# Attention output projection for the first six batches moved to a three-product split float32r matmul, with its split operands, their storage and their synchronisation

A Trainium2 kernel in raw Bass, reviewed for correctness before it was run.

## The reference

~~~python
import numpy as np
import jax
import jax.numpy as jnp
def _softmax(x, axis=-1):
    return jax.nn.softmax(x, axis=axis)
def _gelu(x):
    return jax.nn.gelu(x, approximate=True)
def _silu(x):
    return jax.nn.silu(x)
def _sigmoid(x):
    return jax.nn.sigmoid(x)
def _layernorm(x, axis=-1, eps=1e-05):
    m = jnp.mean(x, axis=axis, keepdims=True)
    v = jnp.var(x, axis=axis, keepdims=True)
    return (x - m) / jnp.sqrt(v + eps)
def _scatter_add(tgt, idx, src, axis=0):
    return tgt.at[idx].add(src)
def _segment_sum(src, seg, n):
    return jax.ops.segment_sum(src, seg, n)
kernel_name = 'mk_xattn_ffn_d1_seqx_r4_c909bc'
def setup_inputs(seed: int=0):
    np.random.seed(seed)
    _w = jnp.asarray
    def _rec_inputs():
        import jax
        import jax.numpy as jnp
        _rk = jax.random.key(seed)
        x = 7.22e-05 + 1 * jax.random.normal(jax.random.fold_in(_rk, 1), (8, 256, 512), jnp.float32)
        _lenS = 256 - jax.random.randint(jax.random.fold_in(_rk, 7), (8,), 0, max(1, 256 // 4) + 1, jnp.int32)
        _lenS2 = 256 - jax.random.randint(jax.random.fold_in(_rk, 8), (8,), 0, max(1, 256 // 4) + 1, jnp.int32)
        _ctx_2048P = jax.random.normal(jax.random.fold_in(_rk, 11), (8, 16, 512), jnp.float32)
        _ctx_2048c = jax.random.dirichlet(jax.random.fold_in(_rk, 511), 0.3 * jnp.ones((16,), jnp.float32), (8, 256))
        _ctx_2048t = jnp.einsum('bsk,bkd->bsd', _ctx_2048c, _ctx_2048P)
        _ctx_2048t = _ctx_2048t * jax.lax.rsqrt(jnp.mean(jnp.square(_ctx_2048t)) + 1e-12) * 0.953939
        ctx_2048 = 4.13588e-05 + 0.999923 * (_ctx_2048t + 0.3 * jax.random.normal(jax.random.fold_in(_rk, 611), (8, 256, 512), jnp.float32))
        return (x, ctx_2048)
    x, ctx_2048 = _rec_inputs()
    def _L0_xattn_setup():
        import jax, jax.numpy as jnp
        import numpy as np
        N_HEADS = 16
        K_CH = 256 // N_HEADS
        SCALE = 1.0 / np.sqrt(K_CH)
        key = jax.random.key(seed)
        ks = jax.random.split(key, 10)
        B, C, T = (4, 256, 512)
        Cout = 256
        xavier = lambda k, o, i: jax.random.uniform(k, (o, i), jnp.float32, -1.0, 1.0) * np.sqrt(6.0 / (o + i))
        return {'x': jax.random.normal(ks[0], (B, C, T), jnp.float32), 'c': jax.random.normal(ks[1], (B, C, T), jnp.float32), 'Wq': xavier(ks[2], C, C), 'bq': jnp.zeros((C,), jnp.float32), 'Wk': xavier(ks[3], C, C), 'bk': jnp.zeros((C,), jnp.float32), 'Wv': xavier(ks[4], C, C), 'bv': jnp.zeros((C,), jnp.float32), 'Wo': xavier(ks[5], Cout, C), 'bo': jnp.zeros((Cout,), jnp.float32)}
    _L0_xattn_all = _L0_xattn_setup()
    _L0_xattn_in = {k: v for k, v in _L0_xattn_all.items() if k in ('Wq', 'bq', 'Wk', 'bk', 'Wv', 'bv', 'Wo', 'bo')}
    del _L0_xattn_all
    def _L0_ffn_setup():
        import jax, jax.numpy as jnp
        import numpy as np
        B, S, D = (4, 512, 512)
        E, F, K = (8, 256, 2)
        SF = 256
        EPS = 1e-06
        def _rmsnorm(x, w, eps=EPS):
            var = jnp.mean(x * x, axis=-1, keepdims=True)
            return x * jax.lax.rsqrt(var + eps) * w
        key = jax.random.key(seed)
        ks = jax.random.split(key, 9)
        g = lambda k, shape, scale: jax.random.normal(k, shape, jnp.float32) * scale
        return {'x': g(ks[0], (B, S, D), 1.0), 'rms_weight': jnp.ones((D,), jnp.float32), 'router_w': g(ks[1], (D, E), 0.02), 'w_gate': g(ks[2], (E, D, F), 0.02), 'w_up': g(ks[3], (E, D, F), 0.02), 'w_down': g(ks[4], (E, F, D), 0.02), 'sw_gate': g(ks[5], (D, SF), 0.02), 'sw_up': g(ks[6], (D, SF), 0.02), 'sw_down': g(ks[7], (SF, D), 0.02)}
    _L0_ffn_all = _L0_ffn_setup()
    _L0_ffn_in = {k: v for k, v in _L0_ffn_all.items() if k in ('rms_weight', 'router_w', 'w_gate', 'w_up', 'w_down', 'sw_gate', 'sw_up', 'sw_down')}
    del _L0_ffn_all
    return {'x': x, 'ctx_2048': ctx_2048, 'L0_xattn_Wq': _L0_xattn_in['Wq'], 'L0_xattn_bq': _L0_xattn_in['bq'], 'L0_xattn_Wk': _L0_xattn_in['Wk'], 'L0_xattn_bk': _L0_xattn_in['bk'], 'L0_xattn_Wv': _L0_xattn_in['Wv'], 'L0_xattn_bv': _L0_xattn_in['bv'], 'L0_xattn_Wo': _L0_xattn_in['Wo'], 'L0_xattn_bo': _L0_xattn_in['bo'], 'L0_ffn_rms_weight': _L0_ffn_in['rms_weight'], 'L0_ffn_router_w': _L0_ffn_in['router_w'], 'L0_ffn_w_gate': _L0_ffn_in['w_gate'], 'L0_ffn_w_up': _L0_ffn_in['w_up'], 'L0_ffn_w_down': _L0_ffn_in['w_down'], 'L0_ffn_sw_gate': _L0_ffn_in['sw_gate'], 'L0_ffn_sw_up': _L0_ffn_in['sw_up'], 'L0_ffn_sw_down': _L0_ffn_in['sw_down']}
def reference(x, ctx_2048, L0_xattn_Wq, L0_xattn_bq, L0_xattn_Wk, L0_xattn_bk, L0_xattn_Wv, L0_xattn_bv, L0_xattn_Wo, L0_xattn_bo, L0_ffn_rms_weight, L0_ffn_router_w, L0_ffn_w_gate, L0_ffn_w_up, L0_ffn_w_down, L0_ffn_sw_gate, L0_ffn_sw_up, L0_ffn_sw_down):
    import jax
    import jax.numpy as jnp
    def _L0_xattn_ref(x, c, Wq, bq, Wk, bk, Wv, bv, Wo, bo):
        import jax, jax.numpy as jnp
        import numpy as np
        N_HEADS = 16
        K_CH = 256 // N_HEADS
        SCALE = 1.0 / np.sqrt(K_CH)
        B, C, T = x.shape
        H, K = (N_HEADS, K_CH)
        q = jnp.einsum('oc,bct->bot', Wq, x) + bq[None, :, None]
        k = jnp.einsum('oc,bct->bot', Wk, c) + bk[None, :, None]
        v = jnp.einsum('oc,bct->bot', Wv, c) + bv[None, :, None]
        q = q.reshape(B, H, K, T)
        k = k.reshape(B, H, K, -1)
        v = v.reshape(B, H, K, -1)
        scores = jnp.einsum('bhkt,bhks->bhts', q, k) * SCALE
        p = jax.nn.softmax(scores, axis=-1)
        out = jnp.einsum('bhts,bhks->bhkt', p, v)
        out = out.reshape(B, H * K, T)
        return jnp.einsum('oc,bct->bot', Wo, out) + bo[None, :, None]
    def _L0_ffn_ref(x, rms_weight, router_w, w_gate, w_up, w_down, sw_gate, sw_up, sw_down):
        import jax, jax.numpy as jnp
        import numpy as np
        B, S, D = (4, 512, 512)
        E, F, K = (8, 256, 2)
        SF = 256
        EPS = 1e-06
        def _rmsnorm(x, w, eps=EPS):
            var = jnp.mean(x * x, axis=-1, keepdims=True)
            return x * jax.lax.rsqrt(var + eps) * w
        b, s, d = x.shape
        e = router_w.shape[1]
        h = _rmsnorm(x, rms_weight)
        ht = h.reshape(-1, d)
        t = ht.shape[0]
        logits = ht @ router_w
        probs = jax.nn.softmax(logits, axis=-1)
        topv, topi = jax.lax.top_k(probs, K)
        topv = topv / jnp.sum(topv, axis=-1, keepdims=True)
        w_dense = jnp.zeros((t, e), ht.dtype).at[jnp.arange(t)[:, None], topi].set(topv)
        g = jnp.einsum('td,edf->tef', ht, w_gate)
        u = jnp.einsum('td,edf->tef', ht, w_up)
        eo = jnp.einsum('tef,efd->ted', jax.nn.silu(g) * u, w_down)
        moe = jnp.einsum('te,ted->td', w_dense, eo)
        sh = jax.nn.silu(ht @ sw_gate) * (ht @ sw_up) @ sw_down
        return (moe + sh).reshape(b, s, d)
    x = x + _L0_xattn_ref(_layernorm(x, axis=-1), ctx_2048, L0_xattn_Wq, L0_xattn_bq, L0_xattn_Wk, L0_xattn_bk, L0_xattn_Wv, L0_xattn_bv, L0_xattn_Wo, L0_xattn_bo)
    x = x + _L0_ffn_ref(_layernorm(x, axis=-1), L0_ffn_rms_weight, L0_ffn_router_w, L0_ffn_w_gate, L0_ffn_w_up, L0_ffn_w_down, L0_ffn_sw_gate, L0_ffn_sw_up, L0_ffn_sw_down)
    return x
_drawn_inputs = setup_inputs
def setup_inputs(seed=0):
    import zlib
    import numpy as np
    out = dict(_drawn_inputs(seed))
    spreads = {'L0_xattn_bq': (0.0, 0.1),
     'L0_xattn_bk': (0.0, 0.8),
     'L0_xattn_bv': (0.0, 0.1),
     'L0_xattn_bo': (0.0, 0.1),
     'L0_ffn_rms_weight': (1.0, 0.6)}
    factors = {}
    for name, (base, spread) in spreads.items():
        noise = np.random.default_rng([zlib.crc32(name.encode()), seed]).standard_normal(out[name].shape)
        drawn = base * np.exp(spread * noise) if base else spread * noise
        out[name] = jnp.asarray(drawn.astype(out[name].dtype))
    for name, factor in factors.items():
        out[name] = (out[name] * factor).astype(out[name].dtype)
    return out
~~~

## The kernel before

This version passed the check below.

Parts that the change does not touch are left out, as marked.

~~~python
from contextlib import ExitStack
import concourse.bass as bass
from concourse import mybir
ALU = mybir.AluOpType
ACT = mybir.ActivationFunctionType
BF16 = mybir.dt.bfloat16
F32 = mybir.dt.float32
F32R = mybir.dt.float32r
I32 = mybir.dt.int32
AX_X = mybir.AxisListType.X
P = 128
B, C, T = 8, 256, 512
KCH = 16
SCALE = float(KCH) ** -0.5
HALVES = 2 * B
HH = 8
CT = C // P
TT = T // P
GH = 4
UNITS = HH * TT
STEPS = UNITS // GH
NEWTON = 3
GROUPS2 = HH // GH
HALF_UNITS = UNITS // GROUPS2
FILL = 384
MAXBUF = 3
STBUF = 3
TILES = 2
PAIRS = HH // TILES
HALFP = P // TILES
PARTS = 2
PRODUCTS = 3
SROWS = KCH * PRODUCTS
FIRST = 3
NBUF = 4
LN_EPS, RMS_EPS = 1e-5, 1e-6
E, F, D = 8, 256, T
FT, DT = F // P, D // P
NTILE = B * C // P
TOPK = 2
BLOCKS = NTILE * TOPK + E - 1
GT = 4
GROUPS = NTILE // GT
STORED = 8
YCUT = 2
DY = D // YCUT
def xattn_ffn_kernel(nc, x, ctxt, wqkv_t, wo_t, bias_cols, rms_w, router_t, gate_up, down,
# ... lines 48 to 50 left out
    parts_dram = nc.dram_tensor("parts_dram", [NBUF, 2, PARTS, P, T], F32, kind="Internal").ap()
    den_dram = nc.dram_tensor("den_dram", [HH, T], F32, kind="Internal").ap()
    rec_dram = nc.dram_tensor("rec_dram", [HH, T], F32, kind="Internal").ap()
    num_dram = nc.dram_tensor("num_dram", [HH // GH, GH, KCH, T], F32, kind="Internal").ap()
    h_rows = nc.dram_tensor("h_rows", [NTILE * P + P, D], F32, kind="Internal").ap()
    out_t = [out[0:NTILE * P, :].rearrange("(n p) t -> n p t", p=P) for out in outs]
    rows_dram = nc.dram_tensor("rows_dram", [NBUF, PARTS, HH * TT, P], F32, kind="Internal").ap()
    with ExitStack() as outer:
        def sem(name):
            return outer.enter_context(nc.semaphore(name))
        def sb(name, shape, dt=F32, stack=outer):
            return stack.enter_context(nc.sbuf_tensor(name, shape, dt))
        x_sb = sb("x_sb", [P, B * CT, T])
        ident = sb("ident", [P, P])
        zeros = sb("zeros", [P, D])
        stats = sb("stats", [P, B * CT, 6])
        mv = sb("mv", [P, B * CT, 2])
        rstd = sb("rstd", [P, B * CT])
        rs_a = sb("rs_a", [P, B * CT])
        rs_b = sb("rs_b", [P, B * CT])
        rs_c = sb("rs_c", [P, B * CT])
        rstd2 = sb("rstd2", [P, B * CT])
        with ExitStack() as same_place:
            pv_raw = sb("pv_raw", [P, 2, HH // GH, T], F32, same_place)
        act_parts = sb("act_parts", [P, 2 * HH // GH * T], F32R)
        attn = sb("attn", [P, 2, CT, T])
        recip = sb("recip", [P, T])
        den = sb("den", [P, HH * T // P])
        bo_all = sb("bo_all", [P, CT])
        bias = sb("bias", [P, 4, CT])
        bqk, bo_col, bv_col = bias[:, 0:2, :], bias[:, 2, :], bias[:, 3, :]
        w_o = sb("w_o", [P, CT, C])
        warm = sb("warm", [P, 1])
        with ExitStack() as same_place:
            sh_gu = sb("sh_gu", [P, DT, 2 * F], F32, same_place)
        c_high = sb("c_high", [P, 2, CT, T], F32R)
        with ExitStack() as same_place:
            sh_dn = sb("sh_dn", [P, FT, D], F32, same_place)
        xn_high = sb("xn_high", [P, CT, T], F32R)
        w_rt = sb("w_rt", [P, DT, E])
        rms_bc = sb("rms_bc", [P, D])
        front_loaded = sem("front_loaded")
        shared_loaded = sem("shared_loaded")
        with ExitStack() as same_place:
            rows_or_down = sb("rows_or_down", [P, NTILE * D], F32, same_place)
        stacks = sb("stacks", [P, NTILE * D], F32R)
        with ExitStack() as same_place:
            early = sb("early", [P, NTILE * D], F32, same_place)
        down_high = sb("down_high", [P, NTILE * D], F32R)
        front_ps = outer.enter_context(nc.psum_tensor("front_ps", [P, 3, T], F32))
        tr_ps = front_ps[:, 0:2, :]
# ... lines 102 to 104 left out
        ht_high = stacks[:, :].rearrange("p (g a t) -> p g a t", a=DT, t=GT * P)
        ht_low = down_high[:, :].rearrange("p (g a t) -> p g a t", a=DT, t=GT * P)
        sh_high_ready = sem("sh_high_ready")
        sh_split = sem("sh_split")
# ... lines 109 to 115 left out
        lg_ready = sem("lg_ready")
        attn_ctx = ExitStack()
        def asb(name, shape, dt=F32):
            return sb(name, shape, dt, attn_ctx)
        def aps(name, shape, dt=F32):
            return attn_ctx.enter_context(nc.psum_tensor(name, shape, dt))
        STACK = PAIRS * T
        taken = {"early": 0}
        def piece(size):
            low = taken["early"]
            taken["early"] = low + size
            return early[:, low:low + size]
        def stack(name, i):
            if i < 2:
                low = STACK * (i + 2 * (name == "k_stack"))
                return stacks[:, low:low + STACK].rearrange("p (h t) -> p h t", t=T)
            return asb(f"{name}{i}", [P, PAIRS, T], F32R)
        with ExitStack() as same_place:
            w_t = sb("w_t", [P, 3, CT, C], F32, same_place)
        w_parts = asb("w_parts", [P, 2 * 3 * CT * C], F32R)
        w_low, w_high = (w_parts[:, 3 * CT * C * i:3 * CT * C * (i + 1)].rearrange("p (i o c) -> p i o c", i=3, c=C) for i in range(2))
        sh_gu_high = w_parts[:, 0:DT * 2 * F].rearrange("p (a f) -> p a f", a=DT)
        sh_gu_low = c_high[:, :, :, :].rearrange("p i o t -> p (i o t)").rearrange("p (a f) -> p a f", a=DT)
        q_stack = [stack("q_stack", i) for i in range(NBUF)]
        k_stack = [stack("k_stack", i) for i in range(NBUF)]
        c_sb = piece(2 * CT * T).rearrange("p (i o t) -> p i o t", i=2, t=T)
        xn = piece(CT * T).rearrange("p (o t) -> p o t", t=T)
        c_low = down_high[:, 0:2 * CT * T].rearrange("p (i o t) -> p i o t", i=2, t=T)
        xn_low = down_high[:, 2 * CT * T:3 * CT * T].rearrange("p (o t) -> p o t", t=T)
        qk32 = piece(2 * T).rearrange("p (i t) -> p i t", t=T)
        parts = piece(2 * PARTS * T).bitcast(F32R).rearrange("p (i s t) -> p i s t", i=2, t=T)
        v_t = [piece(TT * HH * 32).rearrange("p (s h k) -> p s h k", s=TT, k=32) for i in range(2)]
        v_t += [asb(f"v_t{i}", [P, TT, HH, 32]) for i in range(2, NBUF)]
        probs = asb("probs", [P, 2, 4, T])
        negmax = asb("negmax", [P, 2, HH * TT])
        nm_parts = asb("nm_parts", [HH * TT, PARTS, P], F32R)
        smax_ps = front_ps
        st_ps = aps("st_ps", [P, STBUF, T])
        pv_ps = aps("pv_ps", [P, T])
        proj_ps = aps("proj_ps", [P, T])
        ident_ready = sem("ident_ready")
        v_ones = sem("v_ones")
        w_loaded = sem("w_loaded")
        wv_loaded = sem("wv_loaded")
        wo_loaded = sem("wo_loaded")
        b_loaded = sem("b_loaded")
        c_loaded = [sem(f"c_loaded{i}") for i in range(2)]
        x_loaded = [sem(f"x_loaded{b}") for b in range(B)]
        bo_ready = sem("bo_ready")
        var_ready = sem("var_ready")
        warmed = sem("warmed")
        dve_step = sem("dve_step")
        xn_ready = sem("xn_ready")
        scale_ready = sem("scale_ready")
        w_high_ready = sem("w_high_ready")
        w_split = sem("w_split")
        c_high_ready = sem("c_high_ready")
        c_split = sem("c_split")
        xn_high_ready = sem("xn_high_ready")
        xn_split = sem("xn_split")
        qk_ready = sem("qk_ready")
        qk32_ready = sem("qk32_ready")
        high_ready = sem("high_ready")
        low_ready = sem("low_ready")
        parts_written = [sem(f"parts_written{i}") for i in range(2)]
        stack_loaded = [sem(f"stack_loaded{i}") for i in range(NBUF)]
        v_ready = sem("v_ready")
        vt_copied = sem("vt_copied")
        s_ready = sem("s_ready")
        max_done = sem("max_done")
        nm_turned = sem("nm_turned")
        nm_high = sem("nm_high")
        ones_set = sem("ones_set")
        ones_loaded = sem("ones_loaded")
        nm_parts_ready = sem("nm_parts_ready")
        rows_written = sem("rows_written")
        first_loaded = sem("first_loaded")
        rows_loaded = [sem(f"rows_loaded{i}") for i in range(NBUF)]
# ... lines 194 to 205 left out
        num_loaded = sem("num_loaded")
        attn_ready = sem("attn_ready")
        y_ready = sem("y_ready")
        stats_ready = sem("stats_ready")
        x1_ready = sem("x1_ready")
        KQ_UNITS = (2, 6)
        FIRST_UNITS = (2, 4, 8, 10)
        AHEAD = 4
        def turn_unit(s):
            return 16 if s == 0 else 12
        def late_units(s):
            return (10, 14) if s == 0 else (18, 26)
        def value_batch(s):
            return s // 2 + 1 if s % 2 == 0 and s // 2 + 1 < B else None
        def maxima_until(s, u):
            pairs = u // TILES + 1
            if s == 0:
                ahead = min(UNITS + AHEAD + 4 * pairs, UNITS + AHEAD + 4 + 3 * pairs, UNITS + AHEAD + 12 + 2 * pairs)
            elif s < 3:
                ahead = min(80 + 36 * (s - 1) + 3 * pairs, 84 + 36 * (s - 1) + 2 * pairs)
            else:
                ahead = UNITS * (s + 2) - 8 + 2 * pairs
            return min(ahead, UNITS * HALVES)
        def turns(n):
            return n + 2
        def values_before(s):
            return 2 * min((s - 1) // 2 + 2, B) if s > 0 else 2
        def outputs_before(s):
            return max((s - 2) // 2, 0)
        X1_START = CT + 1
        ATTN_START = 1
        LAST = CT * (B - 1)
        EARLY = LAST - CT
        count = {"step": 0, "var": 0}
        def out_batch(s):
            return (s - 3) // 2 if s % 2 == 1 and s >= 3 else None
        def smax_bank(i):
            return smax_ps[:, i % MAXBUF, :]
# ... lines 244 to 255 left out
        def num_in(sp, n):
            sp.wait_ge(num_written, 16 * GH * (n + 1))
            if n >= 4:
                sp.wait_ge(x1_ready, X1_START + CT * (n // 2 - 1))
            sp.dma_start(attn[:, n // 2 % 2, n % 2, :],
                         num_dram.rearrange("g j k t -> (g j k) t")).then_inc(num_loaded, 16)
        def rec_out(sp, n):
            sp.wait_ge(den_inverted, n + 1)
            sp.wait_ge(attn_ready, ATTN_START + n)
            sp.dma_start(rec_dram.rearrange("h (q r) -> (h q) r", r=HH * T // P), den[:, :]
                         ).then_inc(rec_written, 16)
        def rec_in(sp, n):
            sp.wait_ge(rec_written, 16 * (n + 1))
            sp.dma_start(recip[:, :], rec_dram.rearrange("h (o t) -> h o t", o=1).broadcast_to([HH, KCH, T])
                         ).then_inc(rec_loaded, 16)
        def project_out(pe, b, o, kt, bank):
            if kt == 0 and o == 0:
                pe.wait_ge(attn_ready, ATTN_START + 2 * (b + 1))
                pe.wait_ge(vt_copied, values_before(2 * b + 3))
                pe.wait_ge(nm_parts_ready, turns(min(2 * b + 4, HALVES - 1)))
            if kt == 0 and (b > 0 or o > 0):
                pe.wait_ge(x1_ready, X1_START + 2 * b + o)
            mm = nc.tensor.matmul(bank, w_o[:, kt, o * P:(o + 1) * P], attn[:, b % 2, kt, :],
                                  start=(kt == 0), stop=(kt == CT - 1))
            if kt == CT - 1:
                mm.then_inc(y_ready, 1)
        def chained(dve, ins):
            count["step"] += 1
            ins.then_inc(dve_step, 1)
            dve.wait_ge(dve_step, count["step"])
        def row_stats(dve, lo, hi):
            for b in range(lo // CT, hi // CT):
                dve.wait_ge(x_loaded[b], 16)
                for t in range(CT * b, CT * (b + 1)):
                    last = nc.vector.bn_stats(stats[:, t, :], x_sb[:, t, :])
            chained(dve, last)
        def row_variance(dve, lo, hi):
            for t in range(lo, hi):
                last = nc.vector.bn_aggr(mv[:, t, :], stats[:, t, :])
            chained(dve, last)
            nc.vector.tensor_scalar(rs_a[:, lo:hi], mv[:, lo:hi, 1], LN_EPS, None, ALU.add).then_inc(var_ready, 1)
        def row_rstd(dve, lo, hi, dst, done=None):
            count["var"] += 1
            dve.wait_ge(var_ready, count["var"])
            chained(dve, nc.vector.tensor_scalar(rs_b[:, lo:hi].bitcast(I32), rs_a[:, lo:hi].bitcast(I32), 1, None,
                                                 ALU.arith_shift_right))
            chained(dve, nc.vector.tensor_scalar(rs_b[:, lo:hi].bitcast(I32), rs_b[:, lo:hi].bitcast(I32), -1.0, float(0x5F3759DF),
                                                 ALU.mult, ALU.add))
            for i in range(NEWTON):
                chained(dve, nc.vector.tensor_tensor(rs_c[:, lo:hi], rs_b[:, lo:hi], rs_b[:, lo:hi], ALU.mult))
                chained(dve, nc.vector.scalar_tensor_tensor(out=rs_c[:, lo:hi], in0=rs_c[:, lo:hi], scalar=-0.5, in1=rs_a[:, lo:hi],
                                                            op0=ALU.mult, op1=ALU.mult))
                last = nc.vector.scalar_tensor_tensor(out=(rs_b if i < NEWTON - 1 else dst)[:, lo:hi], in0=rs_c[:, lo:hi], scalar=1.5,
                                                      in1=rs_b[:, lo:hi], op0=ALU.add, op1=ALU.mult)
                if i < NEWTON - 1 or done is None:
                    chained(dve, last)
                else:
                    last.then_inc(done, 1)
        def row_scale(dve, lo, hi, steps=(0, 1, 2)):
            if 0 in steps:
                row_variance(dve, lo, hi)
            if 1 in steps:
                row_rstd(dve, lo, hi, rstd)
                chained(dve, nc.vector.tensor_tensor(rs_a[:, lo:hi], mv[:, lo:hi, 1], rstd[:, lo:hi], ALU.mult))
                chained(dve, nc.vector.tensor_tensor(rs_a[:, lo:hi], rs_a[:, lo:hi], rstd[:, lo:hi], ALU.mult))
                nc.vector.tensor_scalar(rs_a[:, lo:hi], rs_a[:, lo:hi], RMS_EPS, None, ALU.add).then_inc(var_ready, 1)
            if 2 in steps:
                row_rstd(dve, lo, hi, rstd2)
# ... lines 324 to 327 left out
        def divide(eng, n):
            eng.wait_ge(rec_loaded, 16 * (n + 1))
            eng.wait_ge(num_loaded, 16 * (n + 1))
            half = attn[:, n // 2 % 2, n % 2, :]
            eng.tensor_tensor(half, half, recip[:, :], ALU.mult).then_inc(attn_ready, 1)
        def residual(dve, b, o, bank):
            dve.wait_ge(y_ready, 2 * b + o + 1)
            t = CT * b + o
            nc.vector.scalar_tensor_tensor(out=x_sb[:, t, :], in0=bank, scalar=bo_all[:, o:o + 1],
# ... lines 337 to 340 left out
        def make_h(dve, t):
            nc.vector.scalar_tensor_tensor(out=h_all[:, t, :], in0=x_sb[:, t, :], scalar=mv[:, t, 0:1], in1=rms_bc[:, :],
                                           op0=ALU.subtract, op1=ALU.mult).then_inc(h_part, 1)
            dve.wait_ge(h_part, t + 1)
            nc.vector.tensor_scalar(h_all[:, t, :], h_all[:, t, :], rstd[:, t:t + 1], None, ALU.mult).then_inc(h_ready, 1)
        def ht_of(t):
            return ht_all[:, t // GT, :, t % GT * P:(t % GT + 1) * P]
        def turned_h(t):
            return tr_ps[:, t % 2, :].rearrange("p (a t) -> p a t", a=DT)
        def turn_h(pe, t):
# ... lines 351 to 357 left out
            for a in range(DT):
                mm = nc.tensor.transpose(tr_ps[:, t % 2, a * P:(a + 1) * P], h_all[:, t, a * P:(a + 1) * P], ident[:, :])
            mm.then_inc(h_turned, 1)
        def logits(pe, t):
            pe.wait_ge(ht_ready, t + 1)
            for a in range(DT):
                mm = nc.tensor.matmul(lg_ps[:, t, :], ht_all[:, t // GT, a, t % GT * P:(t % GT + 1) * P], w_rt[:, a, :],
                                      start=(a == 0), stop=(a == DT - 1))
            mm.then_inc(lg_ready, 1)
        def split_ht(pool, g):
            pool.wait_ge(h_stored, 16 * (2 * GT if g < 2 else GT * (g + 1)))
            pool.wait_ge(h_turned, GT * (g + 1))
            pool.wait_ge(lg_ready, GT * (g + 1))
            nc.gpsimd.tensor_copy(ht_high[:, g, :, :], ht_all[:, g, :, :]).then_inc(ht_high_ready, 1)
            pool.wait_ge(ht_high_ready, g + 1)
            nc.gpsimd.tensor_tensor(ht_low[:, g, :, :], ht_all[:, g, :, :], ht_high[:, g, :, :].bitcast(F32),
                                    ALU.subtract).then_inc(ht_split, 1)
        def store_h(pool, t):
            pool.wait_ge(h_ready, t + 1)
# ... lines 377 to 388 left out
        with nc.Block() as block:
            @block.sync
            def _(sp):
# ... lines 392 to 394 left out
                sp.dma_start(w_t[:, 2, :, :], wqkv_t[:, 2, :, :]).then_inc(wv_loaded, 16)
                sp.dma_start(w_o[:, :, :], wo_t).then_inc(wo_loaded, 16)
                def load_x(lo, hi):
                    for b in range(lo, hi):
# ... lines 399 to 470 left out
            def _(pool):
# ... lines 472 to 483 left out
                    pool.wait_ge(parts_written[i], 16 * n)
                    nc.gpsimd.tensor_copy(parts[:, i, 0, :], qk32[:, i, :]).then_inc(high_ready, 1)
                def low(n, i):
                    pool.wait_ge(high_ready, 2 * n + i + 1)
                    nc.gpsimd.tensor_tensor(parts[:, i, 1, :], qk32[:, i, :], parts[:, i, 0, :].bitcast(F32),
                                            ALU.subtract).then_inc(low_ready, 1)
                def normalize(b):
                    pool.wait_ge(qk_ready, 4 * b)
                    pool.wait_ge(xn_ready, 2)
                    if b >= 4:
                        pool.wait_ge(scale_ready, 1)
                    for ct in range(CT):
                        t = CT * b + ct
                        last = nc.gpsimd.tensor_scalar(xn[:, ct, :], x_sb[:, t, :], mv[:, t, 0:1], rstd[:, t:t + 1],
                                                       ALU.subtract, ALU.mult)
                    last.then_inc(xn_ready, 1)
                def split_xn(b):
                    pool.wait_ge(xn_ready, b + 1)
                    nc.gpsimd.tensor_copy(xn_high[:, :, :], xn).then_inc(xn_high_ready, 1)
                    pool.wait_ge(xn_high_ready, b - 1)
                    nc.gpsimd.tensor_tensor(xn_low, xn, xn_high[:, :, :].bitcast(F32), ALU.subtract).then_inc(xn_split, 1)
                def split_c(b):
                    pool.wait_ge(c_loaded[b % 2], 16 * (b // 2 + 1))
                    nc.gpsimd.tensor_copy(c_high[:, b % 2, :, :], c_sb[:, b % 2, :, :]).then_inc(c_high_ready, 1)
                    pool.wait_ge(c_high_ready, b - 1)
                    nc.gpsimd.tensor_tensor(c_low[:, b % 2, :, :], c_sb[:, b % 2, :, :], c_high[:, b % 2, :, :].bitcast(F32),
                                            ALU.subtract).then_inc(c_split, 1)
                def split_w(i, lo, hi):
                    nc.gpsimd.tensor_copy(w_high[:, lo:hi, :, :], w_t[:, lo:hi, :, :]).then_inc(w_high_ready, 1)
                    pool.wait_ge(w_high_ready, i + 1)
                    nc.gpsimd.tensor_tensor(w_low[:, lo:hi, :, :], w_t[:, lo:hi, :, :], w_high[:, lo:hi, :, :].bitcast(F32),
                                            ALU.subtract).then_inc(w_split, 1)
                for n in range(FIRST):
                    for i in range(2):
                        if n == FIRST - 1:
                            high(n, i)
                        low(n, i)
                for i in range(2, NBUF):
                    nc.gpsimd.memset(v_t[i][:, :, :, KCH:32], 1.0).then_inc(v_ones, 1)
                for s in range(HALVES):
                    if s + 3 < HALVES:
                        for i in range(2):
                            high(s + 3, i)
                            low(s + 3, i)
                    b = (s + 4) // 2
                    if s % 2 == 0 and b < B:
                        pool.wait_ge(v_ready, 2 * (b - 1))
                        nc.gpsimd.dma_start(c_sb[:, b % 2, :, :], c_t[b]).then_inc(c_loaded[b % 2], 16)
                        normalize(b)
                        split_xn(b)
                        split_c(b)
                    if s == 0:
                        pool.wait_ge(qk_ready, 2 * (FIRST + 1))
                        split_w(0, 0, 2)
                        pool.wait_ge(v_ready, 2 * 2)
                        split_w(1, 2, 3)
                    if s == HALVES - 2:
                        pool.wait_ge(shared_loaded, 16 * 2)
                        nc.gpsimd.tensor_copy(sh_gu_high, sh_gu[:, :, :]).then_inc(sh_high_ready, 1)
                        pool.wait_ge(sh_high_ready, 1)
                        nc.gpsimd.tensor_tensor(sh_gu_low, sh_gu[:, :, :], sh_gu_high.bitcast(F32), ALU.subtract).then_inc(sh_split, 1)
                    if s == HALVES - 1:
                        for t in range(STORED):
                            store_h(pool, t)
                        split_ht(pool, 0)
                    if s > 0:
                        divide(pool, s - 1)
                    if s == HALVES - 1:
                        split_ht(pool, 1)
                    if s == 1:
                        pool.wait_ge(zeros_ready, 1)
                        nc.gpsimd.dma_start(h_rows[NTILE * P:, :], zeros[:, :]).then_inc(dump_cleared, 16)
                        for i in range(YCUT):
                            nc.gpsimd.dma_start(outs[i][NTILE * P:, :], zeros[:, 0:DY]).then_inc(dump_cleared, 16)
                pool.wait_ge(dump_cleared, 16 * (1 + YCUT))
            @block.scalar
            def _(act):
                def qk_bias(n, i):
                    act.wait_ge(qk_ready, 2 * n + i + 1)
                    if n > 0:
                        act.wait_ge(low_ready, 2 * n + i - 1)
                    nc.scalar.activation(qk32[:, i, :], proj_ps[:, :], ACT.Identity,
                                         bias=bqk[:, i, n % 2:n % 2 + 1]).then_inc(qk32_ready, 1)
                def v_copy(b, r):
                    act.wait_ge(v_ready, 2 * b + r + 1)
                    if b >= 2:
                        act.wait_ge(pv_done, STEPS * (2 * b - 2))
                    pieces = proj_ps[:, :].rearrange("p (s c h k) -> p s c h k", s=2, c=2, k=KCH)
                    for half in range(2):
                        last = nc.scalar.activation(v_t[(2 * b + half) % NBUF][:, 2 * r:2 * r + 2, :, 0:KCH],
                                                    pieces[:, :, half, :, :], ACT.Copy)
                    last.then_inc(vt_copied, 1)
                act.wait_ge(b_loaded, 16)
                nc.scalar.activation(warm[:, :], bias[:, 0, 0:1], ACT.Exp, scale=0.0).then_inc(warmed, 1)
                act.wait_ge(warmed, 1)
                for n in range(2):
                    qk_bias(n, 0)
                    qk_bias(n, 1)
                v_copy(0, 0)
                v_copy(0, 1)
                act.wait_ge(ones_set, 1)
                for i in range(NBUF):
                    for tile in range(TILES):
# ... lines 587 to 600 left out
                for s in range(HALVES):
                    proj = s + 3 < HALVES
                    for u in range(UNITS):
# ... lines 604 to 613 left out
                        if proj and u - 2 in KQ_UNITS:
                            qk_bias(s + 3, KQ_UNITS.index(u - 2))
                        if value_batch(s) is not None and u - 2 in late_units(s):
                            v_copy(value_batch(s), late_units(s).index(u - 2))
                pv_copy(2 * HALVES - 1)
            @block.tensor
            def _(pe):
# ... lines 621 to 623 left out
                pe.wait_ge(w_loaded, 16)
                def filler(bank):
                    nc.tensor.matmul(bank, zeros[:, 0:P], zeros[:, 0:bank.shape[-1]], start=True, stop=True)
                def project_qk(n, i, kts=range(CT)):
# ... lines 628 to 659 left out
                    if CT - 1 in kts:
                        mm.then_inc(qk_ready, 1)
                def project_v(b, r):
                    if r == 1:
# ... lines 664 to 668 left out
                    for i in range(2):
# ... lines 670 to 673 left out
                        for kt in range(CT):
# ... lines 675 to 677 left out
                            else:
                                for j, (src, w) in enumerate(((c_high, w_high), (c_high, w_low), (c_low, w_high))):
                                    mm = nc.tensor.matmul(there, src[:, b % 2, kt, here], w[:, 2, kt, :],
                                                          start=(kt == 0 and j == 0), stop=(kt == CT - 1 and j == PRODUCTS - 1))
                    mm.then_inc(v_ready, 1)
                def max_pass(n, u):
                    buf = n % NBUF
# ... lines 685 to 694 left out
                def turn_first(g):
                    if g == 0:
                        pe.wait_ge(qk32_ready, 2 * FIRST)
                    else:
                        pe.wait_ge(nm_parts_ready, 1)
# ... lines 700 to 702 left out
                def turn_max(n):
# ... lines 704 to 706 left out
                    pe.wait_ge(max_done, UNITS * (n + 1))
                    nc.tensor.transpose(proj_ps[0:UNITS, 0:P], negmax[:, n % 2, :], ident[:, :]).then_inc(nm_turned, 1)
                def scores(s, u):
                    g, st, j = u // (GH * TT), u // GH % TT, u % GH
# ... lines 711 to 724 left out
                def pv(k):
# ... lines 726 to 732 left out
                    for j in range(GH):
                        mm = nc.tensor.matmul(pv_ps[32 * j:32 * j + 32, :], v_t[n % NBUF][:, st, GH * g + j, :],
                                              probs[:, k % 2, j, :], start=(st == 0), stop=(st == TT - 1),
                                              tile_position=(0, 32 * j))
                    mm.then_inc(pv_done, 1)
                for n in range(2):
                    for i in range(2):
                        project_qk(n, i)
                pe.wait_ge(wv_loaded, 16)
                for r in range(2):
                    project_v(0, r)
                pe.wait_ge(wo_loaded, 16)
                pe.wait_ge(b_loaded, 16)
                for o in range(CT):
                    for kt in range(CT):
                        mm = nc.tensor.matmul(st_ps[:, 0, o:o + 1], w_o[:, kt, o * P:(o + 1) * P], bv_col[:, kt:kt + 1],
                                              start=(kt == 0), stop=(kt == CT - 1))
                mm.then_inc(bo_ready, 1)
                for _ in range(3):
                    filler(pv_ps[:, :])
# ... lines 753 to 807 left out
            def _(dve):
# ... lines 809 to 829 left out
                def max_parts(i, units):
# ... lines 831 to 835 left out
                    nc.vector.tensor_tensor(nm_parts[0:units, 1, :], proj_ps[0:units, 0:P], nm_parts[0:units, 0, :].bitcast(F32),
                                            ALU.subtract).then_inc(nm_parts_ready, 1)
                nc.vector.memset(zeros[:, :], 0.0).then_inc(zeros_ready, 1)
                nc.vector.memset(recip[:, :], 0.0).then_inc(attn_ready, ATTN_START)
                row_stats(dve, 0, CT)
                row_variance(dve, 0, CT)
# ... lines 842 to 911 left out
        def tps(name, shape, dt=F32):
            return token_ctx.enter_context(nc.psum_tensor(name, shape, dt))
# ... lines 914 to 921 left out
        RING = 4
# ... lines 923 to 925 left out
        NR = 8
# ... lines 927 to 931 left out
        SLOTS = TOPK * NTILE
        VALS = 5
# ... lines 934 to 946 left out
        GROUP = GT * D
        KEPT = 6
# ... lines 949 to 995 left out
        OUT_AFTER = GT - 1
        with nc.Block() as block:
            @block.sync
            def _(sp):
# ... lines 1000 to 1006 left out
                def store_base(t):
                    sp.wait_ge(shared_added, t + 1)
                    for i in range(YCUT):
                        sp.dma_start(out_t[i][t], x_sb[:, t, DY * i:DY * (i + 1)]
                                     ).then_inc(base_first if t < 2 * RING else base_rest, 16)
                for t in range(2 * RING):
                    store_base(t)
# ... lines 1014 to 1025 left out
            def _(pool):
# ... lines 1027 to 1051 left out
                for k in range(BLOCKS):
                    pool.wait_ge(y_copied, k + 1)
                    for i in range(YCUT):
                        if k >= 1:
                            pool.wait_ge(y_added[i], 16 * k)
                        nc.gpsimd.indirect_dma_start(
                            outs[i], bass.IndirectOffsetOnAxis(ap=row_i[:, k:k + 1], axis=0),
                            y_sb[:, k % RING, DY * i:DY * (i + 1)], None, compute_op=ALU.add).then_inc(y_added[i], 16)
                    if k + RING < BLOCKS:
                        gather(k + RING)
# ... lines 1062 to 1117 left out
            def _(pe):
                def shared_gates(j, which=(0, 1)):
# ... lines 1120 to 1131 left out
                    if 1 in which:
                        mm.then_inc(shgu_ready, 1)
                def shared_down(t):
                    g = t // GT
# ... lines 1136 to 1140 left out
                    for c in range(FT):
                        mm = nc.tensor.matmul(tr_ps[:, t % 2, :], sh_act[:, g % 2, c, t % GT * P:(t % GT + 1) * P],
                                              sh_dn[:, c, :], start=(c == 0), stop=(c == FT - 1))
                    mm.then_inc(shdn_ready, 1)
                def out_last(o):
                    pe.wait_ge(ht_ready, EARLY + 1 + o)
# ... lines 1147 to 1180 left out
                for i in range(SLOTS):
                    mm = nc.tensor.matmul(found_ps[:, :], in_part[:, i, :],
                                          in_block[:, i, :, :].rearrange("p v k -> p (v k)"),
                                          start=(i == 0), stop=(i == SLOTS - 1))
                mm.then_inc(found_ready, 1)
                shared_gates(7)
                for t in range(2 * GT, 3 * GT):
# ... lines 1188 to 1190 left out
                def turn_in(k):
# ... lines 1192 to 1196 left out
                    for a in range(DT):
                        mm = nc.tensor.transpose(tr_ps[:, k % 2, a * P:(a + 1) * P], h_in[:, k % RING, a * P:(a + 1) * P],
                                                 ident[:, :])
                    mm.then_inc(in_turned, 1)
                def down(k, expert):
                    pe.wait_ge(actT_ready, k + 1)
# ... lines 1203 to 1206 left out
                    for a in range(FT):
                        for i, (act, w) in enumerate(((act_high, w_dn_high), (act_high, w_dn_low), (act_low, w_dn_high))):
                            mm = nc.tensor.matmul(y_ps[:, k % 2, :], act[:, a, :], w[:, bass.ds(expert, 1), a, :],
                                                  start=(a == 0 and i == 0), stop=(a == FT - 1 and i == PRODUCTS - 1))
                    mm.then_inc(dn_ready, 1)
                def turn_act(k):
                    pe.wait_ge(act_ready, k + 1)
                    if k >= 1:
                        pe.wait_ge(actT_ready, k)
                    for a in range(FT):
                        mm = nc.tensor.transpose(at_ps[:, a, :], act_gu[:, a * P:(a + 1) * P], ident[:, :])
                    mm.then_inc(act_turned, 1)
                expert_reg = [pe.alloc_register(f"expert_reg{i}") for i in range(2)]
                def load_expert(k):
# ... lines 1221 to 1228 left out
                for k in range(BLOCKS):
# ... lines 1230 to 1233 left out
                    for a in range(DT):
                        mm = nc.tensor.matmul(gu_ps[:, :], h_t[:, k % 2, a, :], w_gu[:, bass.ds(expert, 1), a, :],
                                              start=(a == 0), stop=(a == DT - 1))
                    mm.then_inc(gu_ready, 1)
                    if k + 1 < BLOCKS:
                        turn_in(k + 1)
# ... lines 1240 to 1246 left out
            def _(dve):
                V = nc.vector
# ... lines 1249 to 1301 left out
                V.tensor_tensor(chosen[:, :, :], M1, M2, ALU.add).then_inc(chosen_ready, 1)
                V.tensor_tensor(small[:, 2, :], small[:, 1, :], small[:, 0, :], ALU.subtract).then_inc(gap_ready, 1)
                dve.wait_ge(cnt_ready, 1)
                chained(dve, V.tensor_copy(TOT, cnt_ps[:, 1, :, :]))
# ... lines 1306 to 1385 left out
                V.tensor_tensor(weight[:, :], found[:, 2, :], found[:, 4, :], ALU.add)
                V.tensor_scalar(row_i[:, :], found[:, 0, :], dump[:, 0:1], None, ALU.add).then_inc(row_ready, 1)
                shared_act(7)
                def split_down(e):
                    dve.wait_ge(wdn_high, e + 1)
                    V.tensor_tensor(w_dn_low[:, e, :, :], w_dn[:, e, :, :], w_dn_high[:, e, :, :].bitcast(F32),
                                    ALU.subtract).then_inc(wdn_low, 1)
                for e in range(E):
                    shared_add(NTILE - E + e)
                    split_down(e)
                def turn_copy(k):
# ... lines 1397 to 1400 left out
                    dve.wait_ge(actH_ready, k + 1)
                    V.tensor_tensor(act_low, at_ps[:, :, :], act_high.bitcast(F32), ALU.subtract).then_inc(actT_ready, 1)
                for k in range(BLOCKS):
                    if k >= 1:
# ... lines 1405 to 1411 left out
def kernel(**inputs):
# ... lines 1413 to 1442 left out
    for name, value in laid.items():
        a = np.ascontiguousarray(value)
        arrays[f"in_{name}"] = a
        args.append(nc.dram_tensor(f"in_{name}", a.shape, mybir.dt.from_np(a.dtype), kind="ExternalInput").ap())
    for i in range(YCUT):
        args.append(nc.dram_tensor(f"out_{i}", (B * C + P, DY), F32, kind="ExternalOutput").ap())
# ... lines 1449 to 1452 left out
~~~

## The change

The output projection `w_o @ attn` ran as plain fp32 matmuls. For batches 0 to 5 the change replaces each of them with three float32r matmuls over high and low parts, as the q/k/v projections already do, so that the tensor engine spends less time while nearly full fp32 accuracy is kept. GpSimd splits `w_o` once and splits each finished attention batch. To save SBUF, `attn_low` overlays `attn` and `attn_high` overlays `qk32` between two uses. The last two batches stay in fp32, because the storage is then needed for the next phase.

~~~diff
--- before.py
+++ after.py
@@ -72,9 +72,11 @@
         rstd2 = sb("rstd2", [P, B * CT])
         with ExitStack() as same_place:
             pv_raw = sb("pv_raw", [P, 2, HH // GH, T], F32, same_place)
         act_parts = sb("act_parts", [P, 2 * HH // GH * T], F32R)
-        attn = sb("attn", [P, 2, CT, T])
+        with ExitStack() as same_place:
+            attn = sb("attn", [P, 2, CT, T], F32, same_place)
+        attn_low = sb("attn_low", [P, 2, CT, T], F32R)
         recip = sb("recip", [P, T])
         den = sb("den", [P, HH * T // P])
         bo_all = sb("bo_all", [P, CT])
         bias = sb("bias", [P, 4, CT])
@@ -139,8 +141,11 @@
         q_stack = [stack("q_stack", i) for i in range(NBUF)]
         k_stack = [stack("k_stack", i) for i in range(NBUF)]
         c_sb = piece(2 * CT * T).rearrange("p (i o t) -> p i o t", i=2, t=T)
         xn = piece(CT * T).rearrange("p (o t) -> p o t", t=T)
+        attn_high = down_high[:, 3 * CT * T:3 * CT * T + 2 * T].rearrange("p (i t) -> p i t", t=T)
+        w_o_high = asb("w_o_high", [P, CT, C], F32R)
+        w_o_low = asb("w_o_low", [P, CT, C], F32R)
         c_low = down_high[:, 0:2 * CT * T].rearrange("p (i o t) -> p i o t", i=2, t=T)
         xn_low = down_high[:, 2 * CT * T:3 * CT * T].rearrange("p (o t) -> p o t", t=T)
         qk32 = piece(2 * T).rearrange("p (i t) -> p i t", t=T)
         parts = piece(2 * PARTS * T).bitcast(F32R).rearrange("p (i s t) -> p i s t", i=2, t=T)
@@ -168,8 +173,12 @@
         xn_ready = sem("xn_ready")
         scale_ready = sem("scale_ready")
         w_high_ready = sem("w_high_ready")
         w_split = sem("w_split")
+        wo_high_ready = sem("wo_high_ready")
+        wo_split = sem("wo_split")
+        attn_high_ready = sem("attn_high_ready")
+        attn_split = sem("attn_split")
         c_high_ready = sem("c_high_ready")
         c_split = sem("c_split")
         xn_high_ready = sem("xn_high_ready")
         xn_split = sem("xn_split")
@@ -274,10 +283,20 @@
                 pe.wait_ge(vt_copied, values_before(2 * b + 3))
                 pe.wait_ge(nm_parts_ready, turns(min(2 * b + 4, HALVES - 1)))
             if kt == 0 and (b > 0 or o > 0):
                 pe.wait_ge(x1_ready, X1_START + 2 * b + o)
-            mm = nc.tensor.matmul(bank, w_o[:, kt, o * P:(o + 1) * P], attn[:, b % 2, kt, :],
-                                  start=(kt == 0), stop=(kt == CT - 1))
+            cols = slice(o * P, (o + 1) * P)
+            if b < B - 2:
+                if kt == 0 and o == 0:
+                    pe.wait_ge(wo_split, 1)
+                    pe.wait_ge(attn_split, b + 1)
+                for j, (w, a) in enumerate(((w_o_high, attn_high[:, kt, :]), (w_o_high, attn_low[:, b % 2, kt, :]),
+                                            (w_o_low, attn_high[:, kt, :]))):
+                    mm = nc.tensor.matmul(bank, w[:, kt, cols], a, start=(kt == 0 and j == 0),
+                                          stop=(kt == CT - 1 and j == PRODUCTS - 1))
+            else:
+                mm = nc.tensor.matmul(bank, w_o[:, kt, cols], attn[:, b % 2, kt, :],
+                                      start=(kt == 0), stop=(kt == CT - 1))
             if kt == CT - 1:
                 mm.then_inc(y_ready, 1)
         def chained(dve, ins):
             count["step"] += 1
@@ -501,8 +520,14 @@
                     pool.wait_ge(xn_ready, b + 1)
                     nc.gpsimd.tensor_copy(xn_high[:, :, :], xn).then_inc(xn_high_ready, 1)
                     pool.wait_ge(xn_high_ready, b - 1)
                     nc.gpsimd.tensor_tensor(xn_low, xn, xn_high[:, :, :].bitcast(F32), ALU.subtract).then_inc(xn_split, 1)
+                def split_attn(b):
+                    pool.wait_ge(attn_ready, ATTN_START + 2 * (b + 1))
+                    nc.gpsimd.tensor_copy(attn_high[:, :, :], attn[:, b % 2, :, :]).then_inc(attn_high_ready, 1)
+                    pool.wait_ge(attn_high_ready, b + 1)
+                    nc.gpsimd.tensor_tensor(attn_low[:, b % 2, :, :], attn[:, b % 2, :, :], attn_high[:, :, :].bitcast(F32),
+                                            ALU.subtract).then_inc(attn_split, 1)
                 def split_c(b):
                     pool.wait_ge(c_loaded[b % 2], 16 * (b // 2 + 1))
                     nc.gpsimd.tensor_copy(c_high[:, b % 2, :, :], c_sb[:, b % 2, :, :]).then_inc(c_high_ready, 1)
                     pool.wait_ge(c_high_ready, b - 1)
@@ -536,8 +561,16 @@
                         pool.wait_ge(qk_ready, 2 * (FIRST + 1))
                         split_w(0, 0, 2)
                         pool.wait_ge(v_ready, 2 * 2)
                         split_w(1, 2, 3)
+                    if s == 1:
+                        pool.wait_ge(wo_loaded, 16)
+                        nc.gpsimd.tensor_copy(w_o_high[:, :, :], w_o[:, :, :]).then_inc(wo_high_ready, 1)
+                        pool.wait_ge(wo_high_ready, 1)
+                        nc.gpsimd.tensor_tensor(w_o_low[:, :, :], w_o[:, :, :], w_o_high[:, :, :].bitcast(F32),
+                                                ALU.subtract).then_inc(wo_split, 1)
+                    if out_batch(s) is not None and out_batch(s) < B - 2:
+                        split_attn(out_batch(s))
                     if s == HALVES - 2:
                         pool.wait_ge(shared_loaded, 16 * 2)
                         nc.gpsimd.tensor_copy(sh_gu_high, sh_gu[:, :, :]).then_inc(sh_high_ready, 1)
                         pool.wait_ge(sh_high_ready, 1)
@@ -561,8 +594,10 @@
                 def qk_bias(n, i):
                     act.wait_ge(qk_ready, 2 * n + i + 1)
                     if n > 0:
                         act.wait_ge(low_ready, 2 * n + i - 1)
+                    if i == 0 and n >= FIRST + 1 and out_batch(n - 4) is not None:
+                        act.wait_ge(y_ready, CT * (out_batch(n - 4) + 1))
                     nc.scalar.activation(qk32[:, i, :], proj_ps[:, :], ACT.Identity,
                                          bias=bqk[:, i, n % 2:n % 2 + 1]).then_inc(qk32_ready, 1)
                 def v_copy(b, r):
                     act.wait_ge(v_ready, 2 * b + r + 1)
~~~

## The check

The check is the build for the chip, then a run in the instruction-level simulator with its race detector on. The run must end, and the outputs must be finite and agree with the reference within bounds. The ways it can end:

A. it passes
B. a data race: two accesses to the same memory (SBUF, PSUM or DRAM) that nothing orders, a PSUM bank conflict among them
C. a semaphore race: a wait that different increments can meet, or an increment or clear that is not ordered with a wait and can change what the wait sees
D. deadlock or hang: instructions wait on each other for ever, whether the build finds the cycle, the simulator stops, or the run times out
E. NaN or inf turns up in an output or on the way
F. wrong values: finite, but they differ from the reference by more than the check allows
G. a read of memory that was never written or still holds another tile's data, or an access out of bounds
H. the build refuses the kernel: no space, an operand or instruction that the hardware rules do not allow, or a check of the builder such as low-precision accumulation
I. the chip stops the program with an error

## The review, before the run

**`attn_high` over `qk32` (least trusted).** The pieces of `early` run as `c_sb` 0:2048, `xn` 2048:3072 and `qk32` 3072:4096. `attn_high` is `down_high[:, 3072:4096]`, so it has exactly the bytes of `qk32`.
- Pool runs `high(s+3)` and `low(s+3)` for both `i`, then `split_attn((s-3)//2)`, at s = 3, 5, …, 11; at s = 13 it runs `split_attn(5)` without them. ACT's write of `qk32` is ordered before this, since the splits follow `qk_bias(s+3)`.
- The next writer is `qk_bias(s+4, 0)`, with n = 7, 9, 11, 13, 15. It waits for `y_ready >= CT * (out_batch(n - 4) + 1)`, which is 2, 4, 6, 8, 10, so both output tiles of that batch are done. `i = 1` follows in ACT order.
- Batch 5 (s = 13) has no later `qk_bias`.
- `split_attn(b+1)` overwrites `attn_high` only after Pool has taken `qk32` of n = 2b+7. ACT wrote that after `y_ready`, so PE's reads of batch b are over.
- One pair has no semaphore: `low(s+3, i)` reads `qk32`, then Pool's `tensor_copy` overwrites it. This is write-after-read on one in-order engine. Each Q7 core serves the same 16 partitions in both instructions, so the order holds.

**Reuse after half 13.** `ht_all`/`ht_low` group 1 lies on 2048:4096. Its h tiles 4 to 7 lie on the place of `q_stack[1]`, which is in use through half 13. Their PE transposes therefore come after `project_out(5)`. Batches 6 and 7 keep the fp32 branch.

**`attn_low` over `attn`.** `split_attn` waits `attn_ready >= 1 + 2(b+1)`. The divides 0 to 2b+1 have been issued by the end of iteration s-1, so the count is reachable. The subtract writes in place after `attn_high_ready >= b+1`. `divide(s-1)` in the same iteration uses the other slot. `num_in(2b+4)` refills the slot only after `x1_ready` reaches `X1_START + CT*(b+1)`, meaning both residuals of batch b.

**Deadlock.** The new cycle candidate is PE `project_out(b)` → `attn_split` → Pool `low(s+3, 1)` → ACT `qk_bias(s+3, 1)` → PE `project_qk(s+3, 1)`.
- The q/k projections sit at units 2 and 6.
- `project_out` already waits `nm_parts_ready >= turns(2b+4)`, the maxima of half s+1. These are turned at unit 12 of the same half, so `project_out` comes later than unit 6 in PE order.
- `outputs_before(s+1)` is b+1, so both output tiles belong to half s, before the `project_qk` that feeds the waiting `qk_bias`. No cycle is left.
- `split_attn` adds no wait on another engine to Pool.

**Semaphores.** `attn_split` and `attn_high_ready` rise by one per batch from Pool alone and are waited at b+1. `wo_split` rises once, at s = 1, before PE needs it in half 3. `y_ready` is raised by PE alone, in order.

**`w_o` parts.** The copy waits for `wo_loaded`, and the subtract for `wo_high_ready`. `w_o` itself is kept for batches 6 and 7 and for the bias product.

**PSUM.** `start` is set only for kt = 0, j = 0 and `stop` only for the last of six matmuls. The bank and its guards are unchanged.

**Space.** The visible SBUF tensors come to about 207.7 KB per partition. Two new tensors of 2 KiB make about 211.8 KB, against about 208 KiB usable (the Trainium skill, "SBUF — State Buffer"). It is tight but fits, with about 1 KB left. The omitted declarations look like views and semaphores. `w_parts`, which holds `sh_gu_high`, keeps its address, because the new tensors are allocated after it.

**Shapes and dtypes.** `w[:, kt, cols]` is [128,128] and the moving operands are [128,512]. All are F32R, written as F32R by GpSimd in the same forms as `xn_high` and `xn_low`. `num_dram` fills all 128 partitions, so nothing uninitialised is read.

**Numerics.** Only low × low is dropped, as in the other split products. The perturbation is far below typical gaps between router logits.

Chances: A 86%, B 5%, C 1%, D 3%, E 0.5%, F 1.5%, G 0.5%, H 2%, I 0.5%.

Forecast: A

## The result

The version failed with a data race.

~~~text
RaceCondition: Single-core race (core 0)
WRITE(down_high) without proper synchronization with prior op READ(early) which is Pool instruction #63, but this WRITE is only synchronized with Pool instructions through #62.
Prior Instruction I-757 :  PL TensorTensor wait:S[high_ready]>=14 out=[dt.float32r@early_set+5632:[[8192, 128], [1, 512]]] in=[dt.float32@early_set+3584:[[8192, 128], [1, 512]], dt.float32@early_set+5120:[[8192, 128], [1, 512]]] op=AluOpType.subtract  update:S[low_ready]++1
Current Instruction I-759 :  PL TensorCopy wait:S[attn_ready]>=3 out=[dt.float32r@down_high_set+3072:[[8192, 128], [1, 1024]]] in=[dt.float32@attn_set:[[2048, 128], [1, 1024]]]  update:S[attn_high_ready]++1
~~~

## The repair

A later version passed the same check. Against the failing version:

~~~diff
--- before.py
+++ after.py
@@ -517,18 +517,19 @@
                                                        ALU.subtract, ALU.mult)
                     last.then_inc(xn_ready, 1)
                 def split_xn(b):
                     pool.wait_ge(xn_ready, b + 1)
                     nc.gpsimd.tensor_copy(xn_high[:, :, :], xn).then_inc(xn_high_ready, 1)
                     pool.wait_ge(xn_high_ready, b - 1)
                     nc.gpsimd.tensor_tensor(xn_low, xn, xn_high[:, :, :].bitcast(F32), ALU.subtract).then_inc(xn_split, 1)
                 def split_attn(b):
                     pool.wait_ge(attn_ready, ATTN_START + 2 * (b + 1))
+                    pool.wait_ge(low_ready, 2 * min(2 * b + 7, HALVES))
                     nc.gpsimd.tensor_copy(attn_high[:, :, :], attn[:, b % 2, :, :]).then_inc(attn_high_ready, 1)
                     pool.wait_ge(attn_high_ready, b + 1)
                     nc.gpsimd.tensor_tensor(attn_low[:, b % 2, :, :], attn[:, b % 2, :, :], attn_high[:, :, :].bitcast(F32),
                                             ALU.subtract).then_inc(attn_split, 1)
                 def split_c(b):
                     pool.wait_ge(c_loaded[b % 2], 16 * (b // 2 + 1))
                     nc.gpsimd.tensor_copy(c_high[:, b % 2, :, :], c_sb[:, b % 2, :, :]).then_inc(c_high_ready, 1)
                     pool.wait_ge(c_high_ready, b - 1)
                     nc.gpsimd.tensor_tensor(c_low[:, b % 2, :, :], c_sb[:, b % 2, :, :], c_high[:, b % 2, :, :].bitcast(F32),
~~~

## Why

**The fault.** `attn_high` has the same bytes as `qk32`, and Pool overwrites those bytes without waiting for its own last read of them.

- `qk32` is `early` 3072:4096 and `parts` is `early` 4096:6144. `attn_high` is `down_high[:, 3 * CT * T:3 * CT * T + 2 * T]`, that is 3072:4096 of the overlay of `early`.
- The prior instruction in the message reads `early_set+3584` (`qk32[:, 1, :]`) and `early_set+5120` (`parts[:, 1, 0, :]`), and writes `early_set+5632` (`parts[:, 1, 1, :]`). It is `low(n, 1)`. Its wait `2 * n + i + 1` equals 14, so n = 6, which the Pool loop issues at s = 3.
- The current instruction writes 1024 elements at `down_high_set+3072` after `attn_ready` >= 3. It is the first `tensor_copy` of `split_attn(b)`. `ATTN_START + 2 * (b + 1)` = 3 gives b = 0, and `out_batch(3)` is 0, so it too belongs to s = 3.

In Pool order at s = 3 the code runs `high(6, 0)`, `low(6, 0)`, `high(6, 1)`, `low(6, 1)`, then `split_attn(0)`. The other blocks between them are skipped at s = 3.

Two waits are on these two instructions, and neither orders the pair.

- `low(6, 1)` itself waits for `high_ready` 14, which `high(6, 1)` raises. That fits the tool's "only synchronized with Pool instructions through #62", if #62 is `high(6, 1)`. The copy inherits that point but nothing later.
- `pool.wait_ge(attn_ready, ATTN_START + 2 * (b + 1))` asks for 3. DVE's memset raises the count to 1, and `divide(pool, 0)` and `divide(pool, 1)`, issued at s = 1 and s = 2, raise it to 3. Both come before `low(6, 1)`, so this wait says nothing about it.

Before the copy, the completion of `low(6, 1)` is signalled only by `low_ready`, and Pool does not wait on `low_ready` between that instruction and the copy. The detector does not count program order on Pool as order, so it reports a write after an unfinished read.

**The repair.** It is one line, `pool.wait_ge(low_ready, 2 * min(2 * b + 7, HALVES))`.

- `low(n, i)` raises `low_ready` to 2n + i + 1. At s = 2b + 3 the last call issued is `low(2b + 6, 1)`, which makes 2(2b + 7). For b = 0 that is 14, exactly `low(6, 1)`.
- At b = 5, s = 13, the test `s + 3 < HALVES` is false. The last call was `low(15, 1)` at s = 12, and `min` caps the wait at 32.
- The `low` calls waited for are always already issued on Pool, so the wait can be met.

This is a real ordering edge and not only a silenced message: the copy cannot start until the subtraction that reads `qk32` has completed. The repair changes nothing else. The `y_ready` wait in `qk_bias`, the `attn_low` overlay, the `w_o` parts and the three-product matmuls stay as they were, and the repaired version passes with them.

**Not settled.** One report is shown, so whether the later batches would have been reported too is not known. They have the same shape for b = 1 to 4, where `low(2b + 6, 1)` likewise directly precedes `split_attn(b)`. At b = 5 no `low` is issued in that trip.

## On a chip

Probably only the checker objects. The Trainium skill's "GPSIMD Engine Reference" says that core k serves partitions 16k to 16k+15 of every instruction and starts the next one once its own share is done; both instructions cover the same 128 partitions, so each core would read its `qk32` bytes before it overwrites them. The hazard that page measures is a read of partitions another core wrote, which is not this case, and no chip run of this kernel is shown.

## The review in hindsight

The review found the exact pair and dismissed it: "One pair has no semaphore: `low(s+3, i)` reads `qk32`, then Pool's `tensor_copy` overwrites it. This is write-after-read on one in-order engine. Each Q7 core serves the same 16 partitions in both instructions, so the order holds."

That answers what the chip would do. The check is a simulator with its race detector on, and the review assumed without checking that the detector accepts same-engine program order.

The code pointed the other way. In several printed places Pool waits on its own increments where it reuses its results back to back: `pool.wait_ge(high_ready, 2 * n + i + 1)`, `pool.wait_ge(xn_high_ready, b - 1)`, and the change's own `pool.wait_ge(attn_high_ready, b + 1)`. That last wait also covers a write-after-read, since the subtract overwrites `attn`, which the copy has just read. A pair on Pool with no such wait should have raised B far above 5%.

The remaining steps agree with the later passing version, which kept those lines unchanged.

## What to carry to other kernels

When a buffer is laid over another one's bytes, list the last reader of the old contents on the writer's own engine as well, and find the semaphore wait or explicit drain that covers that reader's completion. The race detector shown here did not accept program order on Pool, even for a write after a read. A wait on a count that the same engine raised earlier does not cover that engine's instructions after that increment, so count which instruction the awaited value stands for.
